# A change to a kernel

A Trainium2 kernel in raw Bass for eight cores. Each change is traced through the code before it is run; then its result is given, and at the end why.

## The inputs

The reference program's inputs, by name, type and shape, before any split over the cores:

~~~text
L0_attn_x: float32 [16, 2048, 1024]
L0_attn_past_kv: float32 [16, 64, 64]
L0_attn_W_qkv: float32 [1024, 3072]
L0_attn_gn_weight: float32 [16]
L0_attn_gn_bias: float32 [16]
L0_ffn_Wq: float32 [1024, 2560]
L0_ffn_Wkv: float32 [1024, 5120]
L0_ffn_Ws: float32 [1024, 40]
L0_ffn_Wd: float32 [1024, 40]
L0_ffn_Wo: float32 [64, 5120]
~~~

## The kernel

This version passes the check below. Parts that the changes do not touch are left out, as marked.

~~~python
import numpy as np
import ml_dtypes
import concourse.bass as bass
import concourse.mybir as mybir
from concourse.alu_op_type import AluOpType as OP
from concourse.bass_utils import run_bass_kernel_spmd
from contextlib import ExitStack
F32 = mybir.dt.float32
BF16 = mybir.dt.bfloat16
AF = mybir.ActivationFunctionType
AX = mybir.AxisListType
NB = 2
T = 2048
C = 1024
NT = 16
NCT = 8
NH = 16
NP = 8
EF = 5
NPF = 4
NPAIR = 8
EPS = 1e-5
MARGIN = 1.01
CHUNKS = (
    ((0, 0, 512),),
    ((0, 512, 640), (1, 0, 384)),
    ((1, 384, 640), (2, 0, 256)),
    ((2, 256, 640), (3, 0, 128)),
    ((3, 128, 640),),
)
SEMS = (
    "c0", "const", "pkvz", "pkvd", "pkv", "mbz", "wsd", "whl", "wlow", "dg0", "dg1",
    "xl0", "xl1", "xl2", "bs", "lst", "lnl", "rstd", "nrm", "th0", "th1", "tl0", "tl1",
    "wB0", "wB1", "pj", "qk", "vv", "qg", "kt", "kd", "st", "sm", "um", "rec", "mb", "ro", "re", "rs", "rst0", "rst1",
    "gnv", "gnr", "gna", "gnw", "rrl", "tm", "xb", "x1", "xst0", "xst1", "xst2", "hic", "lo", "lge", "gc", "gat",
    "wF0", "wF1", "wF2", "gt", "ac", "su", "qt0", "qt1", "sq", "mx", "gm", "ga", "gd", "bc", "vo",
    "sg", "ex", "pv", "rl", "oe", "wo", "woz", "zp", "ze", "xr0", "xr1", "yv", "yo0", "yo1",
)
def make_consts():
    c = {}
    c["c_identb"] = np.eye(128, dtype=np.float32).astype(ml_dtypes.bfloat16)
    gamma = 1.0 - 2.0 ** (-5.0 - np.arange(NH, dtype=np.float64))
# ... lines 43 to 75 left out
    def step(name, i):
        next(S[name][i], None)
    def rest(name, i):
        for _ in S[name][i]:
            pass
    for t in range(NT):
        for _ in range(3):
# ... lines 83 to 118 left out
    for A in range(NPAIR):
# ... lines 120 to 141 left out
def build():
    nc = bass.Bass("TRN2", target_bir_lowering=False)
    d = {}
    d["x"] = nc.dram_tensor("x", [NB, T, C], F32, kind="ExternalInput").ap()
    d["Wqkv"] = nc.dram_tensor("Wqkv", [C, 3 * C], F32, kind="ExternalInput").ap()
    d["pkv"] = nc.dram_tensor("pkv", [NP, 128, 64], F32, kind="ExternalInput").ap()
    d["gnw"] = nc.dram_tensor("gnw", [NH], F32, kind="ExternalInput").ap()
    d["gnb"] = nc.dram_tensor("gnb", [NH], F32, kind="ExternalInput").ap()
    d["Wq"] = nc.dram_tensor("Wq", [C, 2560], F32, kind="ExternalInput").ap()
    d["Wkv"] = nc.dram_tensor("Wkv", [C, 5120], F32, kind="ExternalInput").ap()
    d["Wswd"] = nc.dram_tensor("Wswd", [C, 80], F32, kind="ExternalInput").ap()
    d["Wo"] = nc.dram_tensor("Wo", [320, 1024], F32, kind="ExternalInput").ap()
    for k, v in make_consts().items():
        dt = BF16 if v.dtype == ml_dtypes.bfloat16 else F32
        d[k] = nc.dram_tensor(k, list(v.shape), dt, kind="ExternalInput").ap()
    d["y"] = nc.dram_tensor("y", [NB, T, C], F32, kind="ExternalOutput").ap()
    x1d = nc.dram_tensor("x1d", [NB, T, C], F32).ap()
    rd = nc.dram_tensor("rd", [NB, T, C], BF16).ap()
    with ExitStack() as top:
        def sb(st, name, shape, dt):
            return st.enter_context(nc.sbuf_tensor(name, shape, dt))
# ... lines 163 to 166 left out
        e2 = sb(top, "e2", [128, 128], BF16)
        two = sb(top, "two", [2, 130], F32)
        cols = sb(top, "cols", [128, 8], F32)
        gnwB = sb(top, "gnwB", [128, NH], F32)
        gnbB = sb(top, "gnbB", [128, NH], F32)
        whi = sb(top, "whi", [128, 8 * 80], BF16)
        wlo = sb(top, "wlo", [128, 8 * 80], BF16)
        gates_f = [sb(top, f"gatesf{i}", [128, NT * 80], F32) for i in range(2)]
        wsdf = gates_f[1]
        mask_b = [sb(top, f"maskb{i}", [128, NT * 80], BF16) for i in range(2)]
        mv = sb(top, "mv", [128, 2 * NT], F32)
        lnv = sb(top, "lnv", [128, NT], F32)
        rstd = sb(top, "rstd", [128, NT], F32)
        st12 = sb(top, "st12", [128, 12], F32)
        gnst = sb(top, "gnst", [128, 32 * 6], F32)
        gnc = sb(top, "gnc", [128, 48], F32)
        nm = sb(top, "nm", [2, 16], F32)
        bias = sb(top, "bias", [128, 4], F32)
        rl = sb(top, "rl", [128, 8], F32)
        sq = sb(top, "sq", [128, 512], BF16)
        acc = [sb(top, f"acc{i}", [128, 256], F32) for i in range(2)]
        qs = [sb(top, f"qs{i}", [128, 512], BF16) for i in range(2)]
        xn = [sb(top, f"xn{i}", [128, NCT * T], BF16) for i in range(2)]
        wF = [sb(top, f"wF{i}", [128, 8 * 640], BF16) for i in range(2)]
        with ExitStack() as p4:
            qT = [sb(p4, "qT0", [128, T], BF16)]
            kT = [sb(p4, "kT0", [128, T], BF16)]
            va = [sb(p4, "va0", [128, 32 * 65], BF16)]
            prod = [sb(p4, f"prod{i}", [128, 1280], BF16) for i in range(3)]
            wF.append(sb(p4, "wF2", [128, 8 * 640], BF16))
            qT.append(sb(p4, "qT1", [128, T], BF16))
            kT.append(sb(p4, "kT1", [128, T], BF16))
            va.append(sb(p4, "va1", [128, 32 * 65], BF16))
            P = [[sb(p4, f"P{i}{j}", [128, 512], BF16) for j in range(2)] for i in range(4)]
            o_all = sb(p4, "oall", [128, NT * 512], BF16)
            with ExitStack() as p3:
                xs = [sb(p3, f"xs{i}", [128, C], F32) for i in range(3)]
                tmp = sb(p3, "tmp", [128, C], F32)
                hi = [sb(p3, f"hi{i}", [128, C], BF16) for i in range(2)]
                lo = sb(p3, "lo", [128, C], BF16)
                xlT = [sb(p3, f"xlT{i}", [128, C], BF16) for i in range(2)]
                rr = sb(p3, "rr", [128, C], BF16)
                ge = sb(p3, "ge", [128, 320], F32)
                gs = sb(p3, "gs", [128, 320], F32)
                gcnt = sb(p3, "gcnt", [128, 320], F32)
                gcmp = ge
            with ExitStack() as p5:
                wo = sb(p5, "wo", [128, 3 * 1024], BF16)
                x1s = [sb(p5, f"x1s{i}", [128, C], F32) for i in range(2)]
                zprod = [sb(p5, f"zp{i}", [128, 8 * 320 + 64], BF16) for i in range(2)]
                zT = [sb(p5, f"zT{i}", [128, 384], BF16) for i in range(2)]
        with ExitStack() as p2:
            qB = [sb(p2, "qB0", [128, T], BF16)]
            kB = [sb(p2, "kB0", [128, T], BF16)]
            vB = [sb(p2, "vB0", [128, T], BF16)]
# ... lines 222 to 238 left out
        PJ = [top.enter_context(nc.psum_tensor(f"PJ{i}", [128, 512], F32)) for i in range(3)]
        RB = top.enter_context(nc.psum_tensor("RB", [128, 512], F32))
        SP_ = [top.enter_context(nc.psum_tensor(f"S{i}", [128, 512], F32)) for i in range(2)]
        SR = [SP_[0], SP_[1], RB, PJ[2]]
        with ExitStack() as ps1:
            TPB = ps1.enter_context(nc.psum_tensor("TPB", [128, 2048], BF16))
        with ExitStack() as ps2:
            UP = [ps2.enter_context(nc.psum_tensor(f"U{i}", [128, 512], F32)) for i in range(2)]
        s = {n: top.enter_context(nc.semaphore("s_" + n)) for n in SEMS}
        NCONST = 8
        def hi_landed(eng, n):
            eng.wait_ge(s[f"th{n % 2}"], 16 * (n // 2 + 1))
        def lo_landed(eng, m):
            eng.wait_ge(s[f"tl{m % 2}"], 16 * (m // 2 + 1))
        def x_landed(eng, n):
            eng.wait_ge(s[f"xl{n % 3}"], 16 * (n // 3 + 1))
        def x1_stored(eng, last):
            for k in range(3):
                count = sum(1 for n in range(32, last + 1) if n % 3 == k)
                if count:
                    eng.wait_ge(s[f"xst{k}"], 16 * count)
        def retention_over(eng):
            eng.wait_ge(s["re"], 64)
            eng.wait_ge(s["rs"], 64)
            eng.wait_ge(s["rst0"], 16 * 32)
            eng.wait_ge(s["rst1"], 16 * 32)
        def pair_free(eng, A):
            if A == 1:
                retention_over(eng)
            elif A >= 2:
                eng.wait_ge(s["pv"], (A - 1) * 64)
        def row_tile(n):
            return d["x"][n // 16 % 2, n % 16 * 128:(n % 16 + 1) * 128, :]
        def blocks(q):
            if q == 0:
                return [(kind, blk) for blk in range(4) for kind in range(3)]
            return [(kind, blk) for kind in range(3) for blk in range(4)]
        def pj_ring(width):
            n = 0
            while True:
                yield n + 1, PJ[n % width[0]]
                n += 1
        def sync_program(sy):
            def load_x(n):
                sy.dma_start(out=xs[n % 3][:, :], in_=row_tile(n)).then_inc(s[f"xl{n % 3}"], 16)
            def decay(q):
                p = q % NP
                sy.dma_start(out=dm[q % 2][:, :], in_=d["c_dmask"][:, p * 256:(p + 1) * 256]).then_inc(s[f"dg{q % 2}"], 16)
                sy.dma_start(out=gq[q % 2][:, :], in_=d["c_gq"][:, p * 128:(p + 1) * 128]).then_inc(s[f"dg{q % 2}"], 16)
            def transpose_hi(n):
                b, t = n // 16 % 2, n % 16
                sy.dma_start_transpose(out=xn[b].ap().rearrange("p (a t) -> p a t", a=NCT)[:, :, t * 128:(t + 1) * 128],
                                       in_=hi[n % 2][:, :]).then_inc(s[f"th{n % 2}"], 16)
            def ln1(b):
                for t in range(NT):
                    n = b * 16 + t
                    yield
                    yield
                    sy.wait_ge(s["nrm"], n + 1)
                    if n + 3 < 34:
                        load_x(n + 3)
                    transpose_hi(n)
                    yield
            def qkv(q):
                yield
            def ret(q):
                def store(g):
                    k = q * 4 + g
                    sy.wait_ge(s["re"], k + 1)
                    sy.dma_start(out=rd[q // NP, g * 512:(g + 1) * 512, q % NP * 128:(q % NP + 1) * 128].rearrange(
                        "(c t) j -> t c j", c=4), in_=rst[k % 2].ap().rearrange("p (c j) -> p c j", c=4)).then_inc(
                            s[f"rst{k % 2}"], 16)
# ... lines 311 to 330 left out
            def load_r(m):
                sy.dma_start(out=rr[:, :], in_=rd[m // 16, m % 16 * 128:(m % 16 + 1) * 128, :]).then_inc(s["rrl"], 16)
            def gn(b):
                if b:
                    sy.wait_ge(s["tm"], 16 * b)
                sy.wait_ge(s["rst0"], 16 * 16 * (b + 1))
                sy.wait_ge(s["rst1"], 16 * 16 * (b + 1))
                load_r(b * 16)
                yield
# ... lines 340 to 365 left out
            def proj(A):
                p = A % NPF
                for g in range(12):
                    for c in range(5):
                        if c == 1 and 1 <= g <= 8:
                            u = g - 1
                            v = A * 8 + u
                            kind, w = u // 4, u % 4
                            sy.wait_ge(s["su"], A * 24 + 2 * u + 2)
                            if w == 0:
                                pair_free(sy, A)
                            sy.dma_start_transpose(
                                out=(kT if kind else qT)[p % 2][:, w * 512:(w + 1) * 512].rearrange("p (a t) -> p a t", a=4),
                                in_=qs[v % 2][:, :]).then_inc(s[f"qt{v % 2}"], 16)
                        yield
            def att(A):
                yield
            def out(b):
                def store_y(t):
                    sy.wait_ge(s["yv"], (b * 16 + t + 1) * 2)
                    sy.dma_start(out=d["y"][b, t * 128:(t + 1) * 128, :], in_=x1s[t % 2][:, :]).then_inc(
                        s[f"yo{t % 2}"], 16)
                x1_stored(sy, 63)
                sy.wait_ge(s["lo"], 32)
                for i in range(NT + 2):
# ... lines 391 to 399 left out
                    yield
            sy.dma_start(out=cols[:, :], in_=d["c_cols"]).then_inc(s["c0"], 16)
            for n in range(3):
                load_x(n)
# ... lines 404 to 415 left out
        def gpsimd_program(g):
            def weights_b(q):
                p = q % NP
                for kind in range(3):
                    g.dma_start(out=wB[q % 2][:, kind * 1024:(kind + 1) * 1024].rearrange("p (a j) -> p a j", a=8),
                                in_=d["Wqkv"].rearrange("(a p) j -> p a j", p=128)[
                                    :, :, kind * C + p * 128:kind * C + (p + 1) * 128]).then_inc(s[f"wB{q % 2}"], 16)
            def weights_f(i):
                p, kind = i // 3 % NPF, i % 3
                w = d["Wq"] if kind == 0 else d["Wkv"]
                c0 = p * 640 + (2560 if kind == 2 else 0)
                g.dma_start(out=wF[kind].ap().rearrange("p (a j) -> p a j", a=8),
                            in_=w.rearrange("(a p) j -> p a j", p=128)[:, :, c0:c0 + 640]).then_inc(s[f"wF{kind}"], 16)
            def ln1(b):
                yield
            def qkv(q):
                if q + 1 < 2 * NP:
                    if q:
                        g.wait_ge(s["vv"], q * 4)
                    weights_b(q + 1)
                yield
            def ret(q):
# ... lines 438 to 440 left out
                for blk in range(4):
# ... lines 442 to 447 left out
                    g.tensor_tensor(out=qg[:, c0:c0 + 512].rearrange("p (c t) -> p c t", c=4),
                                    in0=qB[q % 2][:, c0:c0 + 512].rearrange("p (c t) -> p c t", c=4),
                                    in1=gq[q % 2].ap().unsqueeze(1).to_broadcast([128, 4, 128]),
                                    op=OP.mult).then_inc(s["qg"], 1)
                    yield
            def gn(b):
                yield
            def prep(b):
                def x_plus_bias(m):
                    n = 32 + m
                    x_landed(g, n)
                    x3 = xs[n % 3].ap().rearrange("p (h j) -> p h j", h=NH)
                    g.tensor_tensor(out=x3, in0=x3, in1=gnc[:, 32:48].unsqueeze(2).to_broadcast([128, NH, 64]),
                                    op=OP.add).then_inc(s["xb"], 1)
                g.wait_ge(s["gnw"], b + 1)
                x_plus_bias(b * 16)
                for t in range(NT):
                    m = b * 16 + t
                    g.wait_ge(s["rrl"], 16 * (m + 1))
                    if m:
                        g.wait_ge(s["lo"], m)
                    g.tensor_tensor(out=tmp.ap().rearrange("p (h j) -> p h j", h=NH),
                                    in0=rr.ap().rearrange("p (h j) -> p h j", h=NH),
                                    in1=gnc[:, 16:32].unsqueeze(2).to_broadcast([128, NH, 64]),
                                    op=OP.mult).then_inc(s["tm"], 1)
                    for _ in range(4):
                        yield
                    if t + 1 < NT:
                        x_plus_bias(m + 1)
                    yield
                    g.wait_ge(s["hic"], m + 1)
                    if m:
                        lo_landed(g, m - 1)
                    g.tensor_tensor(out=lo[:, :], in0=tmp[:, :], in1=hi[m % 2][:, :], op=OP.subtract).then_inc(s["lo"], 1)
                    yield
            def proj(A):
                p = A % NPF
                def expert_sum(c):
                    gc = A * 24 + c
                    u, half = c // 2, c % 2
                    kind, w = u // 4, u % 4
                    v = A * 8 + u
                    pr = prod[gc % 3].ap().rearrange("p (k h e j) -> p k h e j", k=2, e=EF, h=2)
                    a4, b4 = (z.ap().rearrange("p (k h j) -> p k h j", k=2, h=2) for z in acc)
                    g.wait_ge(s["gt"], A * 96 + 4 * c + 4)
                    if gc:
                        g.wait_ge(s["su"], gc)
                    g.tensor_tensor(out=a4, in0=pr[:, :, :, 0], in1=pr[:, :, :, 1], op=OP.add).then_inc(s["ac"], 1)
                    g.tensor_tensor(out=b4, in0=pr[:, :, :, 2], in1=pr[:, :, :, 3], op=OP.add).then_inc(s["ac"], 1)
                    g.wait_ge(s["ac"], 3 * gc + 2)
                    g.tensor_tensor(out=a4, in0=a4, in1=b4, op=OP.add).then_inc(s["ac"], 1)
                    g.wait_ge(s["ac"], 3 * gc + 3)
                    if kind < 2:
                        if half == 0 and v >= 2:
                            g.wait_ge(s[f"qt{v % 2}"], 16 * (v // 2))
                        dst = qs[v % 2][:, half * 256:(half + 1) * 256].rearrange("p (k h j) -> p k h j", k=2, h=2)
                    else:
                        if w == 0 and half == 0:
                            pair_free(g, A)
                        k0 = w * 4 + half * 2
                        dst = va[p % 2].ap().rearrange("p (k h j) -> p k h j", h=2, j=65)[:, k0:k0 + 2, :, 0:64]
                    g.tensor_tensor(out=dst, in0=a4, in1=pr[:, :, :, 4], op=OP.add).then_inc(s["su"], 1)
                if A == NPF:
                    x1_stored(g, 63)
                    g.wait_ge(s["lo"], 32)
                    for c in range(3):
                        n = 128 if c < 2 else 64
                        g.dma_start(out=wo[0:n, c * 1024:(c + 1) * 1024],
                                    in_=d["Wo"][c * 128:c * 128 + n, :]).then_inc(s["wo"], 16)
                for r in range(12):
                    i = A * 3 + r // 4
                    for c in range(5):
                        if r % 4 == 0 and c == 0 and i + 2 < 3 * NPAIR:
                            if i:
                                g.wait_ge(s["gt"], 32 * i)
                            else:
                                g.wait_ge(s["um"], 32)
                                g.wait_ge(s["vv"], 64)
                            weights_f(i + 2)
                        if c == 0 and r:
                            expert_sum(2 * r - 1)
                        if c == 3:
                            expert_sum(2 * r)
                        yield
                expert_sum(23)
            def att(A):
                yield
            def out(b):
                yield
# ... lines 537 to 552 left out
            def bank(signal, reads=1):
                k = n_pj[0] % width[0]
                if holder[k] is not None:
                    te.wait_ge(s[holder[k][0]], holder[k][1])
                n_pj[0] += 1
                filled[signal] = filled.get(signal, 0) + reads
                holder[k] = (signal, filled[signal])
                return PJ[k]
            def ln1(b):
                yield
# ... lines 563 to 592 left out
                def scores(g):
                    if q * 4 + g:
                        te.wait_ge(s["sm"], (q * 4 + g) * 2)
                    for c in range(4):
                        t0 = (g * 4 + c) * 128
                        for hh in range(2):
                            mm = te.matmul(SP_[hh][:, c * 128:(c + 1) * 128], kb[hh * 64:hh * 64 + 64, t0:t0 + 128],
                                           qb[hh * 64:hh * 64 + 64, t0:t0 + 128], start=True, stop=True)
                    mm.then_inc(s["st"], 1)
# ... lines 602 to 653 left out
            def gn(b):
                yield
                te.wait_ge(s["gnv"], b * 5 + 3)
                te.matmul(bank("gnr")[:, 0:2], meanm[:, :], gnc[:, 0:2], start=True, stop=True).then_inc(s["pj"], 1)
                yield
# ... lines 659 to 680 left out
            def proj(A):
                b = A // NPF
                def chunk(r, c):
                    kind, w = r // 4, r % 4
                    if w == 0 and c == 0:
                        te.wait_ge(s[f"wF{kind}"], 16 * (A + 1))
                    ps = bank("gt", len(CHUNKS[c]))
                    o = 0
                    for i, c0, c1 in CHUNKS[c]:
                        t = w * 4 + i
                        for a in range(NCT):
                            mm = te.matmul(ps[:, o:o + c1 - c0], xn[b][:, a * T + t * 128:a * T + (t + 1) * 128],
                                           wF[kind][:, a * 640 + c0:a * 640 + c1], start=(a == 0), stop=(a == NCT - 1))
                        o += c1 - c0
                    mm.then_inc(s["pj"], 1)
                for r in range(12):
                    for c in range(5):
                        chunk(r, c)
                        if c == 1 and 2 <= r <= 9:
                            te.wait_ge(s["sq"], A * 8 + r - 1)
                            te.matmul(bank("mx")[:, :], e2[:, :], sq[:, :], start=True, stop=True).then_inc(s["pj"], 1)
                        if r == 10 and c == 2:
                            te.wait_ge(s["gd"], A + 1)
                            te.matmul(bank("bc")[:, 0:2], two[:, 0:128], nm[:, 14:16], start=True,
                                      stop=True).then_inc(s["pj"], 1)
                        yield
            def att(A):
                p = A % NPF
                qt, kt_, v_ = qT[p % 2], kT[p % 2], va[p % 2]
                te.wait_ge(s["qt0"], 64 * (A + 1))
                te.wait_ge(s["qt1"], 64 * (A + 1))
                te.wait_ge(s["su"], (A + 1) * 24)
                te.wait_ge(s["vo"], A + 1)
                if A == 0:
                    te.wait_ge(s["rec"], 240)
                    te.wait_ge(s["sm"], 128)
                    te.wait_ge(s["re"], 64)
                    te.wait_ge(s[holder[2][0]], holder[2][1])
                    width[0] = 2
                for e in range(66):
                    for f in ((e, e + 1) if e % 2 == 0 and e < 64 else ()):
                        ib, j = f // 16, f % 16
                        for hh in range(2):
                            si = (A * 64 + f) * 2 + hh
                            if si >= 4:
                                te.wait_ge(s["ex"], si - 3)
                            te.matmul(SR[si % 4][:, :], kt_[hh * 64:hh * 64 + 64, j * 128:(j + 1) * 128],
                                      qt[hh * 64:hh * 64 + 64, ib * 512:(ib + 1) * 512], start=True,
                                      stop=True).then_inc(s["sg"], 1)
                    for f in ((e - 3, e - 2) if e % 2 == 1 and e >= 3 else ()):
                        ib, j = f // 16, f % 16
                        te.wait_ge(s["ex"], (A * 64 + f) * 2 + 2)
                        if j == 0 and A * 4 + ib:
                            te.wait_ge(s["oe"], (A * 4 + ib) * 2)
                        for hh in range(2):
                            for i4 in range(4):
                                mm = te.matmul(UP[hh][:, i4 * 65:(i4 + 1) * 65],
                                               P[f % 4][hh][:, i4 * 128:(i4 + 1) * 128],
                                               v_[:, (j * 2 + hh) * 65:(j * 2 + hh + 1) * 65],
                                               start=(j == 0 and i4 == 0), stop=(j == 15 and i4 == 3))
                        mm.then_inc(s["pv"], 1)
                    yield
# ... lines 743 to 771 left out
        def vector_program(v):
# ... lines 773 to 775 left out
            def own():
                n_gc[0] += 1
                v.wait_ge(s["gc"], n_gc[0])
            def stats(n, t):
                x_ = xs[n % 3]
                if n:
                    v.wait_ge(s["lst"], n)
                for half in range(2):
                    ins = v.bn_stats(out=st12[:, half * 6:(half + 1) * 6], in_=x_[:, half * 512:(half + 1) * 512])
                ins.then_inc(s["bs"], 1)
                v.wait_ge(s["bs"], n + 1)
                v.bn_aggr(out=mv[:, 2 * t:2 * t + 2], in_=st12[:, :]).then_inc(s["lst"], 1)
# ... lines 788 to 803 left out
            def qkv(q):
                for kind, blk in blocks(q):
                    next(ring)
                    yield
            def ret(q):
                p = q % NP
                def scores(g):
                    v.wait_ge(s["st"], q * 4 + g + 1)
                    if q * 4 + g >= 2:
                        v.wait_ge(s["ro"], q * 4 + g - 1)
                    for hh in range(2):
                        v.tensor_tensor(out=sd[g % 2][:, hh * 512:(hh + 1) * 512].rearrange("p (c t) -> p c t", c=4),
                                        in0=SP_[hh].ap().rearrange("p (c t) -> p c t", c=4),
                                        in1=dm[q % 2][:, hh * 128:(hh + 1) * 128].unsqueeze(1).to_broadcast([128, 4, 128]),
                                        op=OP.mult).then_inc(s["sm"], 1)
                def out_stats(g):
                    v.wait_ge(s["re"], q * 4 + g + 1)
                    v.bn_stats(out=gnst[:, (p * 4 + g) * 6:(p * 4 + g + 1) * 6], in_=rst[g % 2][:, :]).then_inc(s["rs"], 1)
# ... lines 822 to 826 left out
                if q == 1:
# ... lines 828 to 830 left out
                    v.scalar_tensor_tensor(out=wlo[:, :], in0=whi[:, :], scalar=-1.0, in1=wsdf[:, 0:640], op0=OP.mult,
                                           op1=OP.add).then_inc(s["wlow"], 1)
                yield
                v.wait_ge(s[f"dg{q % 2}"], 32 * (q // 2 + 1))
# ... lines 835 to 838 left out
                for c in range(15):
# ... lines 840 to 844 left out
                    else:
                        v.wait_ge(s["rec"], q * 15 + c)
                        v.scalar_tensor_tensor(out=Mf[:, c * 64:(c + 1) * 64], in0=Mf[:, (c - 1) * 64:c * 64],
                                               scalar=g128[:, p:p + 1], in1=u_, op0=OP.mult,
                                               op1=OP.add).then_inc(s["rec"], 1)
                yield
                scores(1)
# ... lines 852 to 865 left out
            def gn(b):
# ... lines 867 to 874 left out
                v.scalar_tensor_tensor(out=gnc[:, 1:2], in0=gnc[:, 2:3], scalar=gnc[:, 2:3], in1=gnc[:, 3:4],
                                       op0=OP.mult, op1=OP.add).then_inc(s["gnv"], 1)
                yield
                n, ps = next(ring)
# ... lines 879 to 881 left out
                v.scalar_tensor_tensor(out=gnc[:, 6:7], in0=gnc[:, 4:5], scalar=gnc[:, 4:5], in1=gnc[:, 5:6],
                                       op0=OP.mult, op1=OP.subtract).then_inc(s["gnv"], 1)
                yield
                yield
                v.wait_ge(s["gna"], b * 2 + 2)
                v.tensor_scalar(out=gnc[:, 16:32], in0=gnwB[:, :], scalar1=gnc[:, 8:9], scalar2=None,
                                op0=OP.mult).then_inc(s["gnv"], 1)
                v.wait_ge(s["gnv"], g0 + 5)
                v.tensor_scalar(out=gnc[:, 32:48], in0=gnc[:, 16:32], scalar1=gnc[:, 4:5], scalar2=-1.0,
                                op0=OP.mult, op1=OP.mult).then_inc(s["gc"], 1)
                own()
                v.tensor_tensor(out=gnc[:, 32:48], in0=gnc[:, 32:48], in1=gnbB[:, :], op=OP.add).then_inc(s["gnw"], 1)
                yield
            def gates(b, w):
                def part(buf, lo_, dl):
                    return buf.ap().rearrange("p (g e) -> p g e", e=EF)[:, :, lo_:lo_ + EF - dl]
                v.wait_ge(s["lge"], (b * 4 + w + 1) * 4)
                v.tensor_scalar(out=ge[:, :], in0=ge[:, :], scalar1=1.0, scalar2=None, op0=OP.add).then_inc(s["gc"], 1)
                own()
                v.reciprocal(out=gs[:, :], in_=ge[:, :])
                v.tensor_copy(out=gcnt.ap().rearrange("p (g e) -> p g e", e=EF),
                              in_=cols[:, 3:8].unsqueeze(1).to_broadcast([128, 64, EF])).then_inc(s["gc"], 1)
                own()
                yield
                for dl in range(1, EF):
                    v.tensor_tensor(out=part(gcmp, 0, dl), in0=part(gs, dl, dl), in1=part(gs, 0, dl),
                                    op=OP.is_gt).then_inc(s["gc"], 1)
                    own()
                    v.tensor_tensor(out=part(gcnt, 0, dl), in0=part(gcnt, 0, dl), in1=part(gcmp, 0, dl),
                                    op=OP.add).then_inc(s["gc"], 1)
                    own()
                    v.tensor_tensor(out=part(gcnt, dl, dl), in0=part(gcnt, dl, dl), in1=part(gcmp, 0, dl),
                                    op=OP.subtract).then_inc(s["gc"], 1)
                    own()
                    if dl < EF - 1:
                        yield
                v.tensor_scalar(out=mask_b[b][:, w * 320:(w + 1) * 320], in0=gcnt[:, :], scalar1=3.0, scalar2=None,
                                op0=OP.is_lt).then_inc(s["gc"], 1)
                own()
                v.tensor_tensor(out=gates_f[b][:, w * 320:(w + 1) * 320], in0=gs[:, :],
                                in1=mask_b[b][:, w * 320:(w + 1) * 320], op=OP.mult).then_inc(s["gat"], 1)
                yield
            def prep(b):
                gate = iter(())
                for t in range(NT + 2):
                    m = b * 16 + t
                    n = 32 + m
                    next(gate, None)
                    yield
                    next(gate, None)
                    if t < NT:
                        v.wait_ge(s["tm"], m + 1)
                        v.wait_ge(s["xb"], m + 1)
                        v.tensor_tensor(out=xs[n % 3][:, :], in0=xs[n % 3][:, :], in1=tmp[:, :],
                                        op=OP.add).then_inc(s["x1"], 1)
                    yield
                    next(gate, None)
                    if t < NT:
                        v.wait_ge(s["x1"], m + 1)
                        stats(n, t)
                    yield
                    next(gate, None)
                    if t < NT:
                        v.wait_ge(s["rstd"], n + 1)
                        v.tensor_scalar(out=tmp[:, :], in0=xs[n % 3][:, :], scalar1=mv[:, 2 * t:2 * t + 1],
                                        scalar2=rstd[:, t:t + 1], op0=OP.subtract, op1=OP.mult).then_inc(s["nrm"], 1)
                    yield
                    if t > NT:
                        return
                    if t:
                        next(ring)
                    yield
                    if t and t % 4 == 0:
                        gate = gates(b, t // 4 - 1)
                        next(gate)
                    yield
            def proj(A):
                b, p = A // NPF, A % NPF
                pair_free(v, A)
                if A == 0:
                    v.wait_ge(s["ro"], 60)
                    v.wait_ge(s["gat"], 4)
                v.memset(va[p % 2].ap().rearrange("p (g j) -> p g j", j=65)[:, :, 64:65], 1.0).then_inc(s["vo"], 1)
                if A == NPF:
                    v.wait_ge(s["gat"], 8)
                for r in range(12):
                    kind, w = r // 4, r % 4
                    for c in range(5):
                        n, ps = next(ring)
                        v.wait_ge(s["pj"], n)
                        o = 0
                        for i, c0, c1 in CHUNKS[c]:
                            gc = A * 24 + 2 * r + i // 2
                            if c0 == 0 and i % 2 == 0 and gc >= 3:
                                v.wait_ge(s["su"], gc - 2)
                            k0 = (w * 4 + i) * 80 + (40 if kind == 0 else 0) + 2 * p * EF + c0 // 64
                            gate = gates_f[b][:, k0:k0 + (c1 - c0) // 64].unsqueeze(2).to_broadcast([128, (c1 - c0) // 64, 64])
                            v.tensor_tensor(
                                out=prod[gc % 3][:, i % 2 * 640 + c0:i % 2 * 640 + c1].rearrange("p (e j) -> p e j", j=64),
                                in0=ps[:, o:o + c1 - c0].rearrange("p (e j) -> p e j", j=64), in1=gate,
                                op=OP.mult).then_inc(s["gt"], 1)
                            o += c1 - c0
                        if c == 1 and 2 <= r <= 9:
                            u = r - 2
                            n, ps = next(ring)
                            v.wait_ge(s["pj"], n)
                            v.tensor_reduce(out=nm[:, u:u + 1], in_=ps[0:2, :], axis=AX.X, op=OP.max).then_inc(s["mx"], 1)
                            if u == 7:
                                v.wait_ge(s["mx"], A * 8 + 8)
                                v.tensor_reduce(out=nm[:, 8:10], in_=nm[:, 0:8].rearrange("p (q w) -> p q w", q=2),
                                                axis=AX.X, op=OP.max).then_inc(s["gm"], 1)
                                v.wait_ge(s["gm"], 2 * A + 1)
                                v.tensor_tensor(out=nm[:, 10:11], in0=nm[:, 8:9], in1=nm[:, 9:10],
                                                op=OP.mult).then_inc(s["gm"], 1)
                        if r == 10 and c == 0:
                            v.wait_ge(s["ga"], 2 * A + 2)
                            v.tensor_scalar(out=nm[:, 14:16], in0=two[:, 128:130], scalar1=nm[:, 12:13], scalar2=None,
                                            op0=OP.mult).then_inc(s["gd"], 1)
                        if r == 10 and c == 2:
                            next(ring)
                        yield
            def att(A):
                p = A % NPF
                width[0] = 2
                for e in range(66):
                    if e % 16 == 1 and e > 1:
                        ib = e // 16 - 1
                        v.wait_ge(s["pv"], A * 64 + e - 1)
                        for hh in range(2):
                            v.reciprocal(out=rl[:, hh * 4:hh * 4 + 4],
                                         in_=UP[hh][:, 0:260].rearrange("p (i j) -> p i j", j=65)[:, :, 64]).then_inc(
                                             s["rl"], 1)
                        v.wait_ge(s["rl"], 2 * (A * 4 + ib + 1))
                        o4 = o_all.ap().rearrange("p (t h j) -> p t h j", t=NT, h=8)
                        for hh in range(2):
                            v.tensor_tensor(out=o4[:, ib * 4:ib * 4 + 4, 2 * p + hh, :],
                                            in0=UP[hh][:, 0:260].rearrange("p (i j) -> p i j", j=65)[:, :, 0:64],
                                            in1=rl[:, hh * 4:hh * 4 + 4].unsqueeze(2).to_broadcast([128, 4, 64]),
                                            op=OP.mult).then_inc(s["oe"], 1)
                    yield
            def out(b):
                if b == 0:
# ... lines 1024 to 1027 left out
                    v.wait_ge(s["lge"], 32)
                    v.wait_ge(s["lo"], 32)
                    x1_stored(v, 63)
                    v.memset(wo[64:128, 2 * 1024:3 * 1024], 0.0).then_inc(s["woz"], 1)
# ... lines 1032 to 1034 left out
                for i in range(NT + 2):
                    for half in range(2):
                        if i < NT:
# ... lines 1038 to 1043 left out
                            v.tensor_tensor(out=z4, in0=o3.unsqueeze(2).to_broadcast([128, 4, EF, 64]),
                                            in1=m3.unsqueeze(3).to_broadcast([128, 4, EF, 64]),
                                            op=OP.mult).then_inc(s["zp"], 1)
                        if i >= 2:
                            t = i - 2
# ... lines 1049 to 1052 left out
                            v.tensor_tensor(out=x1s[t % 2][:, half * 512:(half + 1) * 512],
                                            in0=x1s[t % 2][:, half * 512:(half + 1) * 512],
                                            in1=ps[:, :], op=OP.add).then_inc(s["yv"], 1)
                        yield
                    if 1 <= i <= NT:
# ... lines 1058 to 1067 left out
        def scalar_program(sc):
            width = [3]
            ring = pj_ring(width)
            def inverse_std(n, t):
                sc.wait_ge(s["lst"], n + 1)
                sc.activation(out=lnv[:, t:t + 1], in_=mv[:, 2 * t + 1:2 * t + 2], func=AF.Ln, bias=cols[:, 0:1],
                              scale=1.0).then_inc(s["lnl"], 1)
                sc.wait_ge(s["lnl"], n + 1)
                sc.activation(out=rstd[:, t:t + 1], in_=lnv[:, t:t + 1], func=AF.Exp, scale=-0.5).then_inc(s["rstd"], 1)
            def ln1(b):
                inverse_std(b * 16, 0)
                for t in range(NT):
                    if t + 1 < NT:
                        inverse_std(b * 16 + t + 1, t + 1)
                    yield
                    yield
                    yield
            def qkv(q):
                for kind, blk in blocks(q):
                    n, ps = next(ring)
                    sc.wait_ge(s["pj"], n)
                    sc.copy(out=(qB, kB, vB)[kind][q % 2][:, blk * 512:(blk + 1) * 512],
                            in_=ps[:, :]).then_inc(s["vv" if kind == 2 else "qk"], 1)
                    yield
            def ret(q):
                def evict(g):
                    k = q * 4 + g
                    sc.wait_ge(s["ro"], k + 1)
                    if k >= 2:
                        sc.wait_ge(s["rs"], k - 1)
                        sc.wait_ge(s[f"rst{k % 2}"], 16 * (k // 2))
                    sc.copy(out=rst[k % 2][:, :], in_=RB[:, :]).then_inc(s["re"], 1)
                if q == 0:
                    sc.wait_ge(s["const"], 16 * NCONST)
                for u in range(2):
                    sc.wait_ge(s["kt"], q * 2 + u + 1)
                    for hh in range(2):
                        sc.activation(out=kd[:, u * 1024:(u + 1) * 1024].rearrange("p (c h j) -> p c h j", c=8, h=2)[:, :, hh],
                                      in_=TPB[:, u * 1024:(u + 1) * 1024].rearrange("p (c h j) -> p c h j", c=8, h=2)[:, :, hh],
                                      func=AF.Copy, scale=kdec[:, 2 * (q % NP) + hh:2 * (q % NP) + hh + 1]).then_inc(s["kd"], 1)
                yield
                yield
# ... lines 1110 to 1133 left out
            def gn(b):
                yield
                next(ring)
                yield
                sc.wait_ge(s["gnv"], b * 5 + 4)
                sc.activation(out=gnc[:, 7:8], in_=gnc[:, 6:7], func=AF.Ln, bias=cols[:, 0:1],
                              scale=-1.0).then_inc(s["gna"], 1)
                sc.wait_ge(s["gna"], b * 2 + 1)
                sc.activation(out=gnc[:, 8:9], in_=gnc[:, 7:8], func=AF.Exp, scale=-0.5).then_inc(s["gna"], 1)
                yield
            def prep(b):
                for t in range(NT + 1):
                    m = b * 16 + t
                    n = 32 + m
                    yield
                    yield
                    if t < NT:
                        inverse_std(n, t)
                    yield
                    yield
                    if t < NT:
                        sc.wait_ge(s["nrm"], n + 1)
                        hi_landed(sc, n - 2)
                        sc.copy(out=hi[n % 2][:, :], in_=tmp[:, :]).then_inc(s["hic"], 1)
                    if t:
                        k, ps = next(ring)
                        sc.wait_ge(s["pj"], k)
                        if (t - 1) % 4 == 0:
                            sc.wait_ge(s["gat"], b * 4 + (t - 1) // 4)
                        sc.activation(out=ge[:, (t - 1) % 4 * 80:((t - 1) % 4 + 1) * 80], in_=ps[:, 0:80], func=AF.Exp,
                                      scale=-1.0).then_inc(s["lge"], 1)
                    yield
                    yield
            def proj(A):
                p = A % NPF
                for r in range(12):
                    for c in range(5):
                        next(ring)
                        if c == 0 and 2 <= r <= 9:
                            u = r - 2
                            z = A * 8 + u
                            kind, w = u // 4, u % 4
                            sc.wait_ge(s[f"qt{z % 2}"], 16 * (z // 2 + 1))
                            if z:
                                sc.wait_ge(s["mx"], z)
                            sc.activation(out=sq[:, :], in_=(kT if kind else qT)[p % 2][:, w * 512:(w + 1) * 512],
                                          func=AF.Square).then_inc(s["sq"], 1)
                        if c == 1 and 2 <= r <= 9:
                            next(ring)
                        if r == 9 and c == 4:
                            sc.wait_ge(s["gm"], 2 * A + 2)
                            sc.activation(out=nm[:, 11:12], in_=nm[:, 10:11], func=AF.Ln, bias=cols[0:2, 1:2],
                                          scale=1.0).then_inc(s["ga"], 1)
                            sc.wait_ge(s["ga"], 2 * A + 1)
                            sc.activation(out=nm[:, 12:13], in_=nm[:, 11:12], func=AF.Exp, bias=cols[0:2, 2:3],
                                          scale=0.5).then_inc(s["ga"], 1)
                        if r == 10 and c == 2:
                            n, ps = next(ring)
                            sc.wait_ge(s["pj"], n)
                            sc.copy(out=bias[:, 2 * (p % 2):2 * (p % 2) + 2], in_=ps[:, 0:2]).then_inc(s["bc"], 1)
                        yield
            def att(A):
                p = A % NPF
                sc.wait_ge(s["bc"], A + 1)
                if A == 0:
                    retention_over(sc)
                width[0] = 2
                for e in range(66):
                    for f in ((e, e + 1) if e % 2 == 0 and e < 64 else ()):
                        k = A * 64 + f
                        for hh in range(2):
                            sc.wait_ge(s["sg"], 2 * k + hh + 1)
                            if hh == 0 and k >= 4:
                                sc.wait_ge(s["pv"], k - 3)
                            sc.activation(out=P[f % 4][hh][:, :], in_=SR[(2 * k + hh) % 4][:, :], func=AF.Exp,
                                          bias=bias[:, 2 * (p % 2) + hh:2 * (p % 2) + hh + 1],
                                          scale=0.125).then_inc(s["ex"], 1)
                    yield
            def out(b):
                for i in range(NT + 2):
                    for half in range(2):
                        if i >= 2:
                            next(ring)
                        yield
                    if 1 <= i <= NT:
                        next(ring)
                    yield
# ... lines 1221 to 1259 left out
~~~

## The check

Each version is built for the chip and then run in the instruction-level simulator with its race detector on. The run must end, and the outputs must be finite and agree with the reference within bounds. A version can fail by a data race, a semaphore race, a deadlock, NaN or inf, wrong values, a read of memory that it has not written, or a refusal by the build. The simulator fills memory that was never written with NaN and refuses most reads of bytes that still belong to an earlier tile. The race detector takes semaphore waits and drains, with what follows from them, as order. Queue order serves between TensorE's matmuls and transposes, except in the row-tile case below; on another engine it does not order a compute instruction's write after an earlier compute instruction's read, whatever the distance. It also counts as data races, when nothing orders them, two engines on one PSUM bank and 32-partition quadrant, reads included; two matmuls from different row tiles of one tiling mode into one bank and quadrant; and two Pool instructions in which different Q7 cores both read or both write the same 16 partitions, the cores being counted from each operand's start partition. A wait on an engine's compute instruction covers its earlier compute instructions. Most reads of SBUF or PSUM bytes last written under another tensor's name are refused, padding included.

## Change 1, to the kernel above

~~~diff
--- before.py
+++ after.py
@@ -30,7 +30,7 @@
 )
 SEMS = (
     "c0", "const", "pkvz", "pkvd", "pkv", "mbz", "wsd", "whl", "wlow", "dg0", "dg1",
-    "xl0", "xl1", "xl2", "bs", "lst", "lnl", "rstd", "nrm", "th0", "th1", "tl0", "tl1",
+    "xl0", "xl1", "xl2", "bs", "lst", "lnl", "rstd", "nrs", "nmr", "nrm", "th0", "th1", "tl0", "tl1",
     "wB0", "wB1", "pj", "qk", "vv", "qg", "kt", "kd", "st", "sm", "um", "rec", "mb", "ro", "re", "rs", "rst0", "rst1",
     "gnv", "gnr", "gna", "gnw", "rrl", "tm", "xb", "x1", "xst0", "xst1", "xst2", "hic", "lo", "lge", "gc", "gat",
     "wF0", "wF1", "wF2", "gt", "ac", "su", "qt0", "qt1", "sq", "mx", "gm", "ga", "gd", "bc", "vo",
@@ -177,6 +177,8 @@
         mv = sb(top, "mv", [128, 2 * NT], F32)
         lnv = sb(top, "lnv", [128, NT], F32)
         rstd = sb(top, "rstd", [128, NT], F32)
+        nrs = sb(top, "nrs", [128, 2], F32)
+        nmr = sb(top, "nmr", [128, 2], F32)
         st12 = sb(top, "st12", [128, 12], F32)
         gnst = sb(top, "gnst", [128, 32 * 6], F32)
         gnc = sb(top, "gnc", [128, 48], F32)
@@ -199,6 +201,7 @@
             va.append(sb(p4, "va1", [128, 32 * 65], BF16))
             P = [[sb(p4, f"P{i}{j}", [128, 512], BF16) for j in range(2)] for i in range(4)]
             o_all = sb(p4, "oall", [128, NT * 512], BF16)
+            o_end = o_all[:, 6144:8192].bitcast(F32)
             with ExitStack() as p3:
                 xs = [sb(p3, f"xs{i}", [128, C], F32) for i in range(3)]
                 tmp = sb(p3, "tmp", [128, C], F32)
@@ -464,8 +467,10 @@
                 for t in range(NT):
                     m = b * 16 + t
                     g.wait_ge(s["rrl"], 16 * (m + 1))
-                    if m:
+                    if b:
                         g.wait_ge(s["lo"], m)
+                    elif m:
+                        g.wait_ge(s["x1"], m)
                     g.tensor_tensor(out=tmp.ap().rearrange("p (h j) -> p h j", h=NH),
                                     in0=rr.ap().rearrange("p (h j) -> p h j", h=NH),
                                     in1=gnc[:, 16:32].unsqueeze(2).to_broadcast([128, NH, 64]),
@@ -475,10 +480,11 @@
                     if t + 1 < NT:
                         x_plus_bias(m + 1)
                     yield
-                    g.wait_ge(s["hic"], m + 1)
+                    g.wait_ge(s["nrm"], 32 + m + 1)
                     if m:
                         lo_landed(g, m - 1)
-                    g.tensor_tensor(out=lo[:, :], in0=tmp[:, :], in1=hi[m % 2][:, :], op=OP.subtract).then_inc(s["lo"], 1)
+                    g.tensor_tensor(out=lo[:, :], in0=(tmp[:, :] if b else o_end), in1=hi[m % 2][:, :],
+                                    op=OP.subtract).then_inc(s["lo"], 1)
                     yield
             def proj(A):
                 p = A % NPF
@@ -896,9 +902,13 @@
                 def part(buf, lo_, dl):
                     return buf.ap().rearrange("p (g e) -> p g e", e=EF)[:, :, lo_:lo_ + EF - dl]
                 v.wait_ge(s["lge"], (b * 4 + w + 1) * 4)
-                v.tensor_scalar(out=ge[:, :], in0=ge[:, :], scalar1=1.0, scalar2=None, op0=OP.add).then_inc(s["gc"], 1)
+                v.tensor_tensor(out=ge[:, :], in0=ge[:, :], in1=cols[:, 4:5].to_broadcast([128, 320]),
+                                op=OP.add).then_inc(s["gc"], 1)
                 own()
-                v.reciprocal(out=gs[:, :], in_=ge[:, :])
+                yield
+                v.reciprocal(out=gs[:, 0:160], in_=ge[:, 0:160])
+                yield
+                v.reciprocal(out=gs[:, 160:320], in_=ge[:, 160:320])
                 v.tensor_copy(out=gcnt.ap().rearrange("p (g e) -> p g e", e=EF),
                               in_=cols[:, 3:8].unsqueeze(1).to_broadcast([128, 64, EF])).then_inc(s["gc"], 1)
                 own()
@@ -928,33 +938,28 @@
                     n = 32 + m
                     next(gate, None)
                     yield
-                    next(gate, None)
                     if t < NT:
                         v.wait_ge(s["tm"], m + 1)
                         v.wait_ge(s["xb"], m + 1)
                         v.tensor_tensor(out=xs[n % 3][:, :], in0=xs[n % 3][:, :], in1=tmp[:, :],
                                         op=OP.add).then_inc(s["x1"], 1)
                     yield
-                    next(gate, None)
                     if t < NT:
                         v.wait_ge(s["x1"], m + 1)
                         stats(n, t)
                     yield
                     next(gate, None)
-                    if t < NT:
-                        v.wait_ge(s["rstd"], n + 1)
-                        v.tensor_scalar(out=tmp[:, :], in0=xs[n % 3][:, :], scalar1=mv[:, 2 * t:2 * t + 1],
-                                        scalar2=rstd[:, t:t + 1], op0=OP.subtract, op1=OP.mult).then_inc(s["nrm"], 1)
-                    yield
-                    if t > NT:
-                        return
-                    if t:
+                    yield
+                    next(gate, None)
+                    if t and t <= NT:
                         next(ring)
                     yield
-                    if t and t % 4 == 0:
+                    if t and t % 4 == 0 and t <= NT:
                         gate = gates(b, t // 4 - 1)
-                        next(gate)
-                    yield
+                    next(gate, None)
+                    yield
+                for _ in gate:
+                    pass
             def proj(A):
                 b, p = A // NPF, A % NPF
                 pair_free(v, A)
@@ -1003,6 +1008,8 @@
             def att(A):
                 p = A % NPF
                 width[0] = 2
+                if A == 0:
+                    v.wait_ge(s["lo"], 16)
                 for e in range(66):
                     if e % 16 == 1 and e > 1:
                         ib = e // 16 - 1
@@ -1149,12 +1156,24 @@
                     yield
                     if t < NT:
                         inverse_std(n, t)
-                    yield
+                        sc.wait_ge(s["rstd"], n + 1)
+                        sc.activation(out=nrs[:, m % 2:m % 2 + 1], in_=rstd[:, t:t + 1], func=AF.Copy,
+                                      scale=-1.0).then_inc(s["nrs"], 1)
+                        sc.wait_ge(s["nrs"], m + 1)
+                        sc.activation(out=nmr[:, m % 2:m % 2 + 1], in_=mv[:, 2 * t:2 * t + 1], func=AF.Copy,
+                                      scale=nrs[:, m % 2:m % 2 + 1]).then_inc(s["nmr"], 1)
                     yield
                     if t < NT:
-                        sc.wait_ge(s["nrm"], n + 1)
+                        sc.wait_ge(s["nmr"], m + 1)
                         hi_landed(sc, n - 2)
-                        sc.copy(out=hi[n % 2][:, :], in_=tmp[:, :]).then_inc(s["hic"], 1)
+                        sc.activation(out=hi[n % 2][:, :], in_=xs[n % 3][:, :], func=AF.Identity,
+                                      bias=nmr[:, m % 2:m % 2 + 1], scale=rstd[:, t:t + 1]).then_inc(s["hic"], 1)
+                    yield
+                    if t < NT:
+                        if m:
+                            sc.wait_ge(s["lo"], m)
+                        sc.activation(out=(tmp[:, :] if b else o_end), in_=xs[n % 3][:, :], func=AF.Identity,
+                                      bias=nmr[:, m % 2:m % 2 + 1], scale=rstd[:, t:t + 1]).then_inc(s["nrm"], 1)
                     if t:
                         k, ps = next(ring)
                         sc.wait_ge(s["pj"], k)
~~~

### Trace

**Step 1. The hunks in order.**
- `SEMS`: adds `nrs` and `nmr`.
- Top allocations: adds `nrs` and `nmr`, each [128, 2] F32.
- `o_end`: an F32 view of `o_all[:, 6144:8192]`, so [128, 1024].
- gpsimd `prep`: `tmp` waits `x1` (b = 0) or `lo` (b = 1). `lo` waits `nrm` at 33 + m and reads `o_end` or `tmp`.
- vector `gates`: the add becomes a `tensor_tensor`, the reciprocal is split in halves, and two yields are added.
- vector `prep`: the normalization goes. The `next(gate, None)` calls move, and a tail loop is added.
- vector `att`: waits `lo` ≥ 16 at A = 0.
- scalar `prep`: computes `nrs` and `nmr`, then `hi` and the F32 normalized row from `xs`. It now increments `nrm`.

**Step 2. Space.** The two tensors add 16 bytes, or 64 if each is padded to 32. The printed tensors come to:
- top: 65536 (xn) + 20480 (wF) + 10240 + 5120 + 2560 + 2048 + 2048 + 1024 + about 2312 of small ones = 111368;
- p4: 67200;
- p3: 12288 + 4096 + 4096 + 2048 + 4096 + 2048 + 3840 = 32512.

The sum is 211080 against about 212992. Lines 163 to 166 hold four more top tensors, so the total cannot be fully formed. Growth of at most 64 bytes is small.

**Step 3. Operands.** `cols[:, 4:5]` must be 1.0. The same columns 3:8 seed `gcnt` as the rank start, and a stable count from 0 to 4 makes column 4 equal 1. The definition is in left-out lines. ScalarE takes scale and bias as [P, 1] pointers, as the Trainium skill states for ACTIVATE, so `bias=nmr[...]` and `scale=rstd[...]` are legal. The result x·rstd − mean·rstd is the old value up to rounding. `hi` and the F32 row come from one formula, so `lo` stays a residual.

**Step 4. Is `nrm` a semaphore race with two incrementing engines?** Vector gives 32 in `ln1`. Scalar's first increment follows `rstd` 33, from `lst` 33, issued on vector after its 32 `nrm` instructions. A wait on an engine's compute instruction covers its earlier compute instructions, so the counts are ordered.

**Step 5. Does scalar overwrite `nmr[m % 2]` under its own earlier reads?** At m = 2 the write to slot 0 follows the reads of m = 0. In trip 1 scalar waited `lo` ≥ 1. That `lo` waited `nrm` ≥ 33, the last reader at m = 0, and `hic` is earlier on the same queue. At m = 16, trip 15 waited `lo` ≥ 15. For `nrs`, `sc.wait_ge(s["nmr"], m + 1)` of trip m − 2 covers the reader. Both are ordered.

**Step 6. Is `hi[n % 2]` written while Pool reads it?** At m = 2, `lo` of m = 0 must be done. Trip 1's wait `lo` ≥ 1 says so, and `hi_landed(sc, n - 2)` covers the transpose.

**Step 7. `tmp` and `o_end`.** For b = 0, `tmp` of m = 1 waits `x1` ≥ 1, the reader of m = 0. `o_end` of m = 1 waits `lo` ≥ 1. For b = 1, scalar writes `tmp` after `rstd`, hence after `lst` and after `x1`. Pool's next write waits `lo` ≥ m. The `lo` ≥ 16 wait in `att(0)` protects `o_all` from early writes.

**Step 8. Do p2 tensors share the `o_end` bytes?** Counted from p4's start, `o_all` is 50816 to 67200 and `o_end` is 63104 to 67200. p2 reuses that start, and its allocations at lines 222 to 238 are left out. This cannot be decided.

**Step 9. Is `xs` refilled before scalar's later read?** `nrm` is now the last read of `xs[n % 3]`. The refill in sync `prep` lies in left-out lines. A refill held by `nrm` would be safe, and one held by `x1` or `hic` alone would not. It stays open.

**Step 10. The gate pieces by trip.** In the old code the resumes of gate 0 ran: trip 4 slot 6 (add, reciprocal, copy), then trip 5 slots 1, 2, 3 and 4. The last gave `gat`. Scalar waits `gat` ≥ 1 at t = 5 in its slot 5, one slot later.

The new code has seven resumes:
- trip 4 slot 6: add;
- trip 5 slot 1: first reciprocal; slot 4: second reciprocal and copy; slot 5: dl 1; slot 6: dl 2;
- trip 6 slot 1: dl 3; slot 4: dl 4, mask and `gat`.

The scalar lines are unchanged: `if (t - 1) % 4 == 0:` then `sc.wait_ge(s["gat"], b * 4 + (t - 1) // 4)`, in trip 5 slot 5. Scalar's in-order queue now stops there until vector has passed five more slots. Trips 9 and 13 repeat it.

**Step 11. Does `prep` alone lock up?** Vector must pass `x1` and `stats` of m = 6 first. `x1` needs `tm` 7 and `xb` 7. Pool's `lo` of m = 5 needs `nrm` 38, which scalar issues in trip 5 before the blocked `gat` wait. `tm` of m = 6 waits `x1` ≥ 6, which is reachable. `stats` needs nothing of scalar's trip 6. `prep` alone has no cycle in the printed lines.

**Step 12. And with the work interleaved?** `proj(0)` on vector waits `ro` ≥ 60, which points to the last retention pair still running there. `gn(0)` waits only for half of the `rst` stores. So `prep(0)` lies among batch 1's `qkv` and `ret` steps. In those, scalar makes `evict(g)`, which gives `re`, and copies the PJ banks. Vector's `out_stats(g)` has `v.wait_ge(s["re"], q * 4 + g + 1)`.

If such a step falls in the five slots, scalar waits for `gat`. That sits behind `out_stats` on vector, which waits for a `re` queued behind scalar's wait. The PJ path tightens this: with three banks and scalar not copying, `bank()` stops TensorE, and with it `st`, on which vector's `scores` waits.

For b = 1, using `tmp` instead of `o_end` suggests attention then owns `o_all`. There `pv` needs `ex` from the same scalar queue. The exact interleave is in lines 83 to 141, left out, so the cycle is likely but not proved.

**Step 13. Vector's yields.** Each trip still has six on both engines. The old early return at t = 17 becomes two extra yields and a drain of `gate`, already finished in trip 17 (slot 1 dl 3, slot 4 `gat`). The ring advances for t = 1 to 16, as before.

**Step 14. Weighing.** The data moves over `nmr`, `hi`, `tmp` and `nrm` are all held by waits. Two doubts rest on unseen lines: p2 under `o_end`, and the refill of `xs`. The fault with the most printed support is `gat` moved from one slot before scalar's wait to five slots after it, while both queues carry other work that needs each other. The forecast is a deadlock in `prep`, at scalar's `gat` wait for t = 5, with real uncertainty because the schedule is not printed.

Verdict before the run: it deadlocks (chance of passing: 42 in 100).

### Result

The version deadlocked.

~~~text
DeadlockException: Deadlock detected!
simulate(): machine quiescent with 5 timeline(s) still parked — deadlock:
  Core 0: DVE waits for ACT, ACT waits for DVE.
  Core 0: DVE is stuck at I-25750 (EventSemaphore, just before kernel.py:827): s_re (Sem139) is 41 and must be >= 42. ACT I-29552 (TensorCopy, kernel.py:1106) would add 1, but comes 5 instructions after I-29547, where ACT is stuck; 22 more instructions would add to it.
  Core 0: ACT is stuck at I-29547 (EventSemaphore, just before kernel.py:1182): s_gat (Sem158) is 0 and must be >= 1. DVE I-25779 (TensorTensor, kernel.py:931) would add 1, but comes 29 instructions after I-25750, where DVE is stuck; 7 more instructions would add to it.
  Core 0: PL is stuck at I-1278 (EventSemaphore, just before kernel.py:486): s_nrm (Sem120) is 38 and must be >= 39. ACT I-29581 (Activation, kernel.py:1175) would add 1, but comes 34 instructions after I-29547, where ACT is stuck; 25 more instructions would add to it.
  Core 0: SP is stuck at I-359 (EventSemaphore, just before kernel.py:311): s_re (Sem139) is 41 and must be >= 42. ACT I-29552 (TensorCopy, kernel.py:1106) would add 1, but comes 5 instructions after I-29547, where ACT is stuck; 22 more instructions would add to it.
  Core 0: PE is stuck at I-7519 (EventSemaphore, just before kernel.py:616): s_re (Sem139) is 41 and must be >= 42. ACT I-29552 (TensorCopy, kernel.py:1106) would add 1, but comes 5 instructions after I-29547, where ACT is stuck; 22 more instructions would add to it.
~~~

## Trying a fix

Steps 10 and 12 found this fault. ACT at line 1182 needs `gat` 1; DVE's gate piece at 931 lies 29 instructions behind line 827, where DVE needs `re` 42; ACT's copy at 1106 lies 5 instructions behind its own wait.

~~~diff
--- before.py
+++ after.py
@@ -949,5 +949,6 @@
                         stats(n, t)
                     yield
-                    next(gate, None)
+                    for _ in gate:
+                        pass
                     yield
                     next(gate, None)
~~~

Draining `gate` in slot 4 puts `gat` one slot before ScalarE's wait again, as in the passing kernel, while slots 2 and 3 stay free and the split reciprocal stays. The drained pieces need only earlier `lge` and their own `gc` counts. No bytes or counts change. The risk left is what the deadlock may have hidden: p2 under `o_end`, the `xs` refill, and batch 1, all resting partly on left-out lines. A pass is the likelier outcome. Chance of passing: 82 in 100.

The patched version read memory that it had not written, or went out of bounds.

~~~text
RuntimeError: Attempt to read data for sbuf tensor pkvb (id: 101) accessed memory that's potentially conflicting with
  - oall (line 162, 
~~~

### A second try, on top of the first

The first try's cause was right: the deadlock no longer shows, and another fault that it hid does. The message, cut after `oall`, names a read of `pkvb` over bytes last written under `oall`. In `prep(0)` only the change's `o_end` writes `o_all`, from ScalarE, in bytes 63104 to 67200 counted from p4's start. That is the overlap step 8 left open. `pkvb` is likely a p2 tensor near that end, and the retention of batch 1 still reads it. A repair that keeps a separate row beside `tmp` for b = 0 has to supply 4096 bytes per partition that are idle during `prep(0)`. Step 2's total leaves no room for a new tensor. `gates_f[1]`, alias `wsdf`, has 1280 F32 columns. As `wsdf` it is read for `wlo` at q = 1; its next printed writer is `gates(1, 0)`. Its first 1024 columns serve.

~~~diff
--- before.py
+++ after.py
@@ -202,5 +202,5 @@
             P = [[sb(p4, f"P{i}{j}", [128, 512], BF16) for j in range(2)] for i in range(4)]
             o_all = sb(p4, "oall", [128, NT * 512], BF16)
-            o_end = o_all[:, 6144:8192].bitcast(F32)
+            o_end = gates_f[1][:, 0:1024]
             with ExitStack() as p3:
                 xs = [sb(p3, f"xs{i}", [128, C], F32) for i in range(3)]
~~~

No p2 tensor lies under the new bytes, and no space is added. ScalarE's first write waits for `lst` 33, behind VectorE's `wlo` instruction. VectorE's first `gates_f[1]` write follows its wait for `tm` 17, which Pool gives after its sixteenth `lo`. The bytes are thus ordered on both sides. What remains is the `xs` refill of step 9, a left-out use of `wsdf`, and batch 1's unseen interleave; these keep some doubt. Chance of passing: 82 in 100.

The patched version passed the check.

The run passed and shows no third fault; the version was not run on a chip. The drain and the move to `gates_f[1]` cure both faults. Given up is part of the spreading: the second reciprocal and every `dl` piece now share slot 4, so the resume in slot 5 and the tail loop do nothing. The `lo` ≥ 16 wait in `att(0)` guarded `o_all` alone and could now go. The place of `pkvb` was a guess at left-out lines.

## Why change 1 failed

The rule for the first fault: in two in-order queues, a wait must not stand ahead of work that the other engine needs before it can signal. This rests on the code's waits. In the passing kernel `gat` came in trip 5, slot 4, one slot before ScalarE's wait, so no VectorE work placed after that wait stood ahead of the increment.

A chip would hang too. The code's in-order waits decide it, and the Trainium skill on hangs names unsatisfiable semaphore waits as a cause.

The rule for the second fault: tensors that share bytes need lifetimes that do not overlap, and a wait among the users of one of them does not protect the other. Before the change, the F32 row stood in `tmp`, a p3 tensor, and nothing wrote `o_all` while batch 1's retention still ran.

The trace in hindsight. The forecast was right, and by the right cause. Step 10 decided it with the resume count, and step 12 named the `out_stats`/`evict` cycle, though it rested on the unseen interleave, which the message settles.

Step 13 is false: "already finished in trip 17 (slot 1 dl 3, slot 4 `gat`)". The gate made at t = 16 has only its first reciprocal in slot 1, the second in slot 4, then dl 1 and dl 2. dl 3 and `gat` come in `for _ in gate`.

Step 8 left open a real second fault, which the deadlock hid until the first try. The doubts of step 3 (the column value) and step 9 (the `xs` refill) rested on left-out lines; the patched version leaves both places as they were and passes.

To carry over. When a producer's work is spread over more yields of interleaved engine programs, recount the slot of its increment against the slot of the other engine's wait. If it falls later, look for work between the two that needs the waiting engine. Before a tensor's bytes are lent to a new use, check every tensor allocated over them for later reads.
